# A change to a kernel

A Trainium2 kernel in raw Bass. Each change is traced through the code before it is run; then its result is given, and at the end why.

## The inputs

From the reference program:

~~~python
kernel_name = 'mk_gnn_preln_d2_gnn_r64_05f278'
~~~

The reference program's inputs, by name, type and shape:

~~~text
x: float32 [100000, 64]
src: int32 [50000]
dst: int32 [50000]
edge_type_8: int32 [50000]
L0_gnn_W0: float32 [64, 64]
L0_gnn_b0: float32 [64]
L0_gnn_W1: float32 [64, 64]
L0_gnn_b1: float32 [64]
L0_gnn_W2: float32 [64, 64]
L0_gnn_b2: float32 [64]
L1_gnn_rel_weight: float32 [8, 4, 64, 64]
L1_gnn_attn_vec: float32 [8, 4, 64]
L1_gnn_rel_emb: float32 [8, 64]
~~~

## The kernel

This version passes the check below. Parts that the changes do not touch are left out, as marked.

~~~python
from contextlib import ExitStack
import numpy as np
import concourse.bass as bass
from concourse import mybir
F32 = mybir.dt.float32
BF16 = mybir.dt.bfloat16
I32 = mybir.dt.int32
ALU = mybir.AluOpType
ACT = mybir.ActivationFunctionType
AX = mybir.AxisListType
P = 128
N, E, D, R, H = 100000, 50000, 64, 8, 4
C = 8
EC = -(-E // P)
SC = -(-(EC + 1) // C) * C
assert SC == EC + 1
NCH = SC // C
# ... lines 18 to 26 left out
MW = H * D + 2 * H
# ... lines 28 to 31 left out
def build(nc, x, src, dst, etype, w, b, rel_weight, attn_vec, out):
    with ExitStack() as ctx:
# ... lines 34 to 54 left out
        wblk = sb("wblk", [P, 3, P])
# ... lines 56 to 68 left out
        onehot = sb("onehot", [P, SC, R], BF16)
        cont = sb("cont", [P, SC])
        ends = sb("ends", [P, SC])
        head = sb("head", [P, SC])
        headend = sb("headend", [P, SC])
        owns = sb("owns", [P, SC])
        goes = sb("goes", [P, SC])
# ... lines 76 to 89 left out
        rows64 = rows[:].rearrange("p v c f -> p (v c f)")[:, 0:2 * C * D].rearrange("p (v c f) -> p v c f", v=2, f=D)
# ... lines 91 to 93 left out
        lnq = sb("lnq", [P, 2, 2 * C, D])
# ... lines 95 to 97 left out
        h0 = sb("h0", [P, 2 * C, D])
        hT = sb("hT", [P, 4, P * 4])
# ... lines 100 to 102 left out
        agghead = sb("agghead", [P, C, D])
        last = sb("last", [P, D])
        prod = sb("prod", [P, C, MW])
        dsrc = sb("dsrc", [P, C])
        small = sb("small", [P, 12, SC])
# ... lines 108 to 110 left out
        zbuf = sb("zbuf", [P, C, D])
        scan_g, scan_cont, scan_sum = (prod[:].rearrange("p c f -> p (c f)")[:, n * D * (C + 1):(n + 1) * D * (C + 1)]
                                       for n in range(3))
        by_feature = [a.rearrange("p (f c) -> p f c", c=C + 1) for a in (scan_g, scan_cont, scan_sum)]
        g_in, cont_in, sums = by_feature
        hdb = sb("hdb", [P, C, D])
        hnext = sb("hnext", [P, D])
        hclose = sb("hclose", [P, D])
        score = sb("score", [P, SC, H])
        dots = sb("dots", [P, 2, SC, H])
        smax = sb("smax", [P, SC, H])
        ex4 = sb("ex4", [P, SC, H])
        edge = sb("edge", [P, H])
# ... lines 124 to 146 left out
        bank = [psum(f"bank{i}", [P, 512]) for i in range(8)]
# ... lines 148 to 157 left out
        s_turn, s_turn_sp, s_turn_dve = sem("pool_turn"), sem("sp_turn"), sem("dve_turn")
# ... lines 159 to 163 left out
        for name in ("xc1", "sq1", "var1", "std1", "h0", "z", "hT", "b1", "b2", "b3", "o1", "o2", "x1", "xc2", "sq2",
                     "var2", "std2", "o3", "step"):
# ... lines 166 to 169 left out
        for name in ("xc1", "sq1", "var1", "std1", "used", "z", "t_ps", "t", "mm", "relu", "back", "u", "xc2", "sq2",
                     "var2", "std2", "o3", "step", "ready", "tiled", "chain", "head", "head_added", "last", "carry"):
            sems_layer[name] = sem("layer_" + name)
        s_self = [sem(f"self_rows_loaded{s}") for s in range(2)]
        s_ust = [sem(f"slots_stored{s}") for s in range(2)]
        s_map_used = sem("row_numbers_made")
        s_loc = [sem(f"attention_rows_loaded{s}") for s in range(2)]
# ... lines 177 to 183 stand in the diff
        s_x1 = [sem(f"message_x1_loaded{s}") for s in range(2)]
        sm = {}
        for name in ("step", "ohc", "oh_ps", "oh", "mask_ps", "mask", "sources", "xm", "raw", "rawsb", "squares", "log",
                     "norms", "tanh_in", "tanh", "ln", "scaled", "agg", "aggsq", "upd", "updsq", "head", "headstep",
                     "o", "chain_end", "carry"):
# ... lines 189 to 192 left out
        def dense_view(t, first):
            return t[first:first + (ND - 1) * NB, :].rearrange("(k p r) f -> k p r f", p=P, r=DC)
        def dense_last(t, first):
            return t[first + (ND - 1) * NB:first + N, :].rearrange("(p r) f -> p r f", r=DC)
# ... lines 197 to 204 left out
        class Marks:
            def __init__(self, eng, semaphore):
                self.eng, self.semaphore, self.base, self.n = eng, semaphore, 0, 0
            def __call__(self, ins):
                self.n += 1
                ins.then_inc(self.semaphore, 1)
                return self.n
            def wait(self, mark):
                self.eng.wait_ge(self.semaphore, self.base + mark)
            def restart(self, base):
                self.base, self.n = base, 0
        class Steps:
            def __init__(self, eng, semaphore):
                self.eng, self.semaphore, self.base, self.n = eng, semaphore, 0, 0
            def __call__(self, ins):
                self.n += 1
                ins.then_inc(self.semaphore, 1)
                self.eng.wait_ge(self.semaphore, self.base + self.n)
            def restart(self, base):
                self.base, self.n = base, 0
        def bc(ap, shape):
            return ap.broadcast_to(shape)
# ... lines 227 to 232 left out
        def used(q, i, s):
# ... lines 234 to 238 left out
        def load_self(sp, L, i, s):
            t = 2 * i + s
            if L > 0 or not (isinstance(t, int) and t < 2):
                sp.wait_ge(sems_layer["used"], at_turn(L, t) - 1)
                if L == 2:
                    sp.wait_ge(sems_layer["u"], at_turn(L, t) - 1)
            if L == 0:
                sp.dma_start(selfr[:, s, :, :], slots_view(xslot)[:, bass.ds(t * C, C), :]).then_inc(s_self[s], 16)
            else:
                sp.dma_start(selfr[:, s, :, 0:D], slots_view(table[L])[:, bass.ds(t * C, C), :]).then_inc(s_self[s], 16)
                if L == 2:
                    sp.dma_start(xd[:, s, :, :], slots_view(xslot)[:, bass.ds(t * C, C), :]).then_inc(s_self[s], 16)
        def store_slots(sp, L, i, s):
# ... lines 252 to 256 left out
            else:
                sp.wait_ge(sems_layer["u"], at_turn(L, t) + 1)
                sp.dma_start(slots_view(x1slot)[:, bass.ds(t * C, C), :], ox[:, s, :, :]).then_inc(s_ust[s], 16)
# ... lines 260 to 281 left out
        def attention_sp(sp):
            def load(i, s):
                k = 2 * i + s
                t = (NCH - 1) - k
                if not (isinstance(k, int) and k < 2):
                    sp.wait_ge(sa["chain"], k - 1)
                    sp.sem_inc(s_turn_sp, 1)
                sp.dma_start(selfr[:, s, :, 0:D], slots_view(table[3])[:, bass.ds(t * C, C), :]).then_inc(s_loc[s], 16)
            def store(i, s):
                t = (NCH - 1) - (2 * i + s)
                sp.wait_ge(s_rows[s], (used(4, i, s) + 1) * (16 * C))
                sp.sem_inc(s_turn_sp, 1)
                sp.dma_start(slots_view(hsrc)[:, bass.ds(t * C, C), :], rows64[:, s, :, :]).then_inc(s_hst[s], 16)
# ... lines 295 to 305 left out
            for s in range(2):
                sp.wait_ge(s_hst[s], 16 * (NCH // 2 + 1 - s))
            sp.wait_ge(sa["bulk_act"], 5)
            def load_sources(i, s):
                t = 2 * i + s
                if not (isinstance(t, int) and t < 2):
                    sp.wait_ge(sm["sources"], 2 * t - 2)
                    sp.sem_inc(s_turn_sp, 1)
# ... lines 314 to 316 left out
            def load_x1(i, s):
                t = 2 * i + s
                if not (isinstance(t, int) and t < 2):
                    sp.wait_ge(sm["o"], t - 1)
                    sp.sem_inc(s_turn_sp, 1)
                sp.dma_start(selfr[:, s, :, 0:D], slots_view(x1slot)[:, bass.ds(t * C, C), :]).then_inc(s_x1[s], 16)
# ... lines 323 to 328 left out
            with sp.Fori(1, NCH // 2 - 1) as i:
# ... lines 330 to 334 left out
            load_x1(NCH // 2 - 1, 1)
            load_x1(NCH // 2, 0)
        def attention_pool(pool, gather_pass, stage):
            for s in range(2):
                pool.wait_ge(s_ust[s], dmas(2, NCH // 2 + 1 - s, s))
# ... lines 340 to 346 stand in the diff
            def head_parts(t, s, m=C):
                if m == C:
                    pool.wait_ge(sm["agg"], t + 1)
                else:
                    pool.wait_ge(sm["chain_end"], 1)
                pool.sem_inc(s_turn, 1)
                for half in range(2):
                    n = min(C // 2, m - half * C // 2)
                    count = HEADSTEPS * t + half * HEADSTEPS // 2
                    def then(ins, k):
                        ins.then_inc(sm["headstep"], 1)
                        pool.wait_ge(sm["headstep"], count + k)
                        pool.sem_inc(s_turn, 1)
# ... lines 360 to 365 left out
                    ins = nc.gpsimd.tensor_tensor(headsum[:], headsum[:], headpart[:, 0, :], ALU.add)
                    then(ins, 4)
                nc.gpsimd.sem_inc(sm["head"], 1)
            def scatter(i, s):
# ... lines 370 to 375 left out
                pool.sem_inc(s_turn, 1)
# ... lines 377 to 387 left out
            with pool.Fori(2, NCH // 2) as i:
                for s in range(2):
                    head_parts(2 * i + s, s)
                    scatter(i - 1, s)
            head_parts(NCH - 1, 0, m=C - 1)
            scatter(NCH // 2 - 1, 0)
            scatter(NCH // 2 - 1, 1)
            scatter(NCH // 2, 0)
# ... lines 396 to 471 stand in the diff
            def ready(ins):
                ops[0] += 1
                ins.then_inc(sa["bulk_op"], 1)
            def after_act():
                acts[0] += 1
                dve.wait_ge(sa["bulk_act"], acts[0])
            a2, b2, ab = small[:, 0, :], small[:, 1, :], small[:, 2, :]
            v = [small[:, n, :] for n in range(12)]
            def log_factor(norm2, into):
                ready(nc.vector.tensor_scalar(v[9], norm2, SQ_FLOOR, None, ALU.max))
                after_act()
                link(nc.vector.tensor_scalar(v[9], v[10], CURV ** 0.5, MIN_NORM, ALU.mult, ALU.max))
                ready(nc.vector.tensor_scalar(v[9], v[9], 1.0 - 1e-5, None, ALU.min))
# ... lines 485 to 525 left out
            link(nc.vector.tensor_scalar(v[10], dstf[:], dstf[:, EC - 1:EC], None, ALU.is_equal))
            link(nc.vector.tensor_scalar(v[10], v[10], BIG, -BIG, ALU.mult, ALU.add))
            for h in range(H):
                for part, value, m, mask in ((0, edge[:, h:h + 1], carryt, v[9]), (1, dots[:, 0, 0, h:h + 1], carrym, v[10])):
                    ready(nc.vector.tensor_scalar(diag[:], ident[:], value, None, ALU.mult))
                    link(nc.vector.tensor_scalar(pen[:], m[:], BIG, -BIG, ALU.mult, ALU.add))
                    acts[0] += 0
                    dve.wait_ge(sa["bulk_pe"], 2 * h + part + 1)
                    link(nc.vector.tensor_tensor(pen[:], pen[:], bank[5][:, 0:P], ALU.add))
                    link(nc.vector.tensor_reduce(hpart[:, part:part + 1], pen[:], AX.X, ALU.max))
                for part, mask in ((0, v[9]), (1, v[10])):
                    link(nc.vector.scalar_tensor_tensor(dots[:, 0, :, h], mask, hpart[:, part:part + 1], dots[:, 0, :, h],
                                                        ALU.add, ALU.max))
# ... lines 539 to 563 stand in the diff
                act.wait_ge(sa["bulk_op"], 2 * n + 2)
                nc.scalar.activation(small[:, 10, :], small[:, 9, :], ACT.Ln, bias=1.0, scale=1.0).then_inc(sa["bulk_ln"], 1)
                act.wait_ge(sa["bulk_ln"], n + 1)
                nc.scalar.activation(small[:, 11, :], small[:, 9, :], ACT.Ln, bias=1.0, scale=-1.0).then_inc(sa["bulk_act"], 1)
            act.wait_ge(sa["bulk_op"], 4 + 2 * H + 1)
            nc.scalar.activation(ex4[:, 0:EC, :], score[:, 0:EC, :], ACT.Exp).then_inc(sa["bulk_act"], 1)
        def score_pe(pe):
            def turn(i, s, k):
                pe.wait_ge(s_rows[s], (used(4, i, s) + 1) * (16 * C))
                if not (isinstance(k, int) and k == 0):
# ... lines 574 to 587 stand in the diff
                                               hT[:, a, q * P:(q + 1) * P], avblk[:], start=True, stop=True)
                ins.then_inc(sa["dots"], 1)
            pe.wait_ge(sa["seed"], 1)
            nc.tensor.matmul(bank[5][:, 0:D], carryt[:], last[:], start=True, stop=True).then_inc(sa["seed_ps"], 1)
            turn(0, 0, 0)
            turn(0, 1, 1)
            with pe.Fori(1, NCH // 2) as i:
# ... lines 595 to 597 left out
            for n in range(2 * H):
                pe.wait_ge(sa["bulk_op"], 4 + n + 1)
                nc.tensor.matmul(bank[5][:, 0:P], ones[:], diag[:], start=True, stop=True).then_inc(sa["bulk_pe"], 1)
        MASKS = 8
        def message_pe(pe):
# ... lines 603 to 610 left out
            def mask(t, n):
                half, q = n // 4, n % 4
                if n == 0:
                    pe.wait_ge(sm["oh"], t + 1)
# ... lines 615 to 627 left out
            def chunk(i, s, last_mask=False, last_chunk=False):
                t = 2 * i + s
                for c in range(C):
                    pe.wait_ge(sm["xm"], t * C + c + 1)
                    if c % 2 == 0 and not (isinstance(t, int) and t == 0):
# ... lines 633 to 638 left out
                    if last_chunk:
                        continue
                    if c == 1:
                        one_hots(t + 1)
                    if c == 6:
                        sources(i + s, 1 - s)
# ... lines 645 to 651 stand in the diff
            sources(0, 0)
            chunk(0, 0)
            chunk(0, 1)
            with pe.Fori(1, NCH // 2) as i:
                chunk(i, 0)
                chunk(i, 1)
            chunk(NCH // 2, 0, last_chunk=True)
# ... lines 659 to 661 left out
        def message_act(act):
            def one_hots_in(t):
                nc.scalar.copy(ohc.rearrange("p (c r) -> p c r", r=R), onehot[:, bass.ds(t * C, C), :]).then_inc(sm["ohc"], 1)
            def one_hots_out(t):
                act.wait_ge(sm["oh_ps"], t + 1)
                nc.scalar.copy(ohT, bank[2][:].bitcast(BF16)[0:R, :]).then_inc(sm["oh"], 1)
            def mask_out(t, n):
# ... lines 669 to 672 left out
                nc.scalar.copy(masks[:, q, 512 * half:512 * half + 512], bank[2 + n % 2][:]).then_inc(sm["mask"], 1)
            def raw_out(t, m):
# ... lines 675 to 679 left out
                nc.scalar.copy(rawsb[:, 2 * m:2 * m + 2, :], bk).then_inc(sm["rawsb"], 1)
            def turn(t, stages="AB", ahead=2):
# ... lines 682 to 686 left out
                nc.scalar.activation(norms, norms, ACT.Exp, scale=0.5).then_inc(sm["norms"], 1)
# ... lines 688 to 703 left out
                if "A" in stages:
                    act.wait_ge(sm["agg"], t + 1)
                    nc.scalar.activation(sqa, aggs_now(t)[:, :, 0:H * D], ACT.Square).then_inc(sm["aggsq"], 1)
# ... lines 707 to 747 left out
        def message_dve(dve):
# ... lines 749 to 771 left out
            def turn(i, s, t, stages="ABC", ahead=True, first=False, last_chunk=False):
# ... lines 773 to 782 left out
                else:
                    dve.sem_inc(sm["squares"], 1)
# ... lines 785 to 879 left out
                if A:
                    dve.wait_ge(sm["scaled"], t + 1)
                    n = C - 1 if last_chunk else C
                    for c in range(n):
                        if c == 0 and first:
                            ins = V.tensor_copy(mine[:, 0, :], prod[:, 0, :])
                        else:
                            before = other[:, C - 1, :] if c == 0 else mine[:, c - 1, :]
                            ins = V.scalar_tensor_tensor(mine[:, c, :], before, cont[:, bass.ds(t * C + c, 1)], prod[:, c, :],
# ... lines 889 to 929 left out
            per = done.n - start
# ... lines 931 to 941 left out
        def _(sp):
# ... lines 943 to 976 left out
        def _(pool):
# ... lines 978 to 1022 left out
            def scatter_map(i, s):
# ... lines 1024 to 1027 left out
                nc.gpsimd.tensor_copy(datar[:, s, :, :], slotdata[:, bass.ds(k * C, C), :]).then_inc(s_idxr, 1)
                pool.wait_ge(s_idxr, NCH + 2 * k + 2)
                pool.sem_inc(s_turn, 1)
# ... lines 1031 to 1043 left out
            for L in range(3):
# ... lines 1045 to 1053 left out
                def free(i, s, L=L):
# ... lines 1055 to 1057 left out
                    return [(sems_layer["used"], at_turn(L, k) - 1)]
# ... lines 1059 to 1064 left out
        def layer_dve(dve, L):
# ... lines 1066 to 1068 left out
            def norm_first(i, s):
                t = 2 * i + s
                g, own = rows[:, s, :, 0:D], selfr[:, s, :, 0:D]
                dve.wait_ge(s_rows[s], (used(1, i, s) + 1) * (16 * C))
# ... lines 1073 to 1078 left out
                V.scalar_tensor_tensor(lnc[:, 0, C:2 * C, :], bc(lns[:, 0, C:2 * C, :], [P, C, D]), -1.0 / D,
                                       own, ALU.mult, ALU.add).then_inc(sl["xc1"], 1)
            def norm_second(i, s):
                t = 2 * i + s
                cols = bass.ds(t * C, C)
# ... lines 1084 to 1086 left out
                V.tensor_reduce(lnv[:, 0, :, 0], lnq[:, 0, :, :], AX.X, ALU.add).then_inc(sl["var1"], 1)
# ... lines 1088 to 1090 left out
                V.tensor_copy(row_of_src[:, cols], tmp[:, 0:C]).then_inc(s_map_used, 1)
            def norm_third(i, s):
# ... lines 1093 to 1100 left out
                V.scalar_tensor_tensor(g_in[:, :, 1:].rearrange("p f c -> p c f"), lnc[:, 0, 0:C, :], 0.0,
                                       bc(lnr[:, 0, 0:C, :], [P, C, D]), ALU.max, ALU.mult).then_inc(sl["used"], 1)
# ... lines 1103 to 1106 left out
                dve.wait_ge(sl["used"], t + 1)
            def running_sum(i, s, last_chunk=False):
                t = 2 * i + s
                n = at_turn(L, t)
                dve.wait_ge(sl["tiled"], n + 1)
                if not (isinstance(n, int) and n == 0):
                    dve.wait_ge(sl["head"], n)
                V.tensor_tensor_scan(scan_sum, scan_cont, scan_g, 0.0, ALU.mult, ALU.add).then_inc(sl["chain"], 1)
                dve.wait_ge(sl["chain"], n + 1)
                if last_chunk:
                    V.tensor_copy(last[:], sums[:, :, C - 1]).then_inc(sl["last"], 1)
                    dve.wait_ge(sl["carry"], L + 1)
                    m = done(V.tensor_copy(sums[:, :, C], bank[6][:, 0:D]))
                    done.wait(m)
                else:
                    done(V.tensor_copy(g_in[:, :, 0], sums[:, :, C]))
            def layer_input(i, s):
                t = 2 * i + s
                n = at_turn(L, t)
                own = h0[:, C:2 * C, :] if L == 0 else selfr[:, s, :, 0:D]
                if L > 0:
                    dve.wait_ge(s_self[s], dmas(L, i + 1, s))
                if L > 0 or not (isinstance(t, int) and t == 0):
                    dve.wait_ge(sl["t_ps"], n)
                m = done(V.tensor_tensor(zbuf[:], sums[:, :, 1:].rearrange("p f c -> p c f"), own, ALU.add))
                done.wait(m)
                if L > 0:
                    dve.sem_inc(sl["used"], 1)
                db = dis[:, bass.ds(t * C, C)].rearrange("p (c k) -> p c k", k=1)
                V.tensor_tensor(zbuf[:], zbuf[:], bc(db, [P, C, D]), ALU.mult).then_inc(sl["z"], 1)
            def rows_first(i, s):
# ... lines 1138 to 1143 left out
                if L < 2:
                    db = dis[:, bass.ds(t * C, C)].rearrange("p (c k) -> p c k", k=1)
                    V.tensor_tensor(o1[:, s, :, :], back, bc(db, [P, C, D]), ALU.mult).then_inc(sl["u"], 1)
# ... lines 1147 to 1154 left out
                V.tensor_reduce(lnv[:, 1, 0:C, 0], lnq[:, 1, 0:C, :], AX.X, ALU.add).then_inc(sl["var2"], 1)
            def rows_second(i, s):
                t = 2 * i + s
                dve.wait_ge(sl["std2"], t + 1)
                m = done(V.reciprocal(lnr[:, 1, 0:C, 0], lnd[:, 1, 0:C, 0]))
                done.wait(m)
                V.scalar_tensor_tensor(o3[:, s, :, :], lnc[:, 1, 0:C, :], 0.0, bc(lnr[:, 1, 0:C, :], [P, C, D]),
                                       ALU.max, ALU.mult).then_inc(sl["o3"], 1)
            def turn(i, s, before=True, after=True):
                behind, ahead = (i + s - 1, 1 - s), (i + s, 1 - s)
                if L == 0:
                    if after:
                        norm_first(*ahead)
                    running_sum(i, s, last_chunk=not after)
                    layer_input(i, s)
                    if after:
                        norm_second(*ahead)
                    if before:
                        rows_first(*behind)
# ... lines 1174 to 1185 stand in the diff
                V.memset(scan_cont, 0.0)
            m = done(V.memset(scan_g, 0.0))
            done.wait(m)
            dve.sem_inc(sl["ready"], 1)
            if L == 0:
# ... lines 1191 to 1193 left out
            turn(0, 0, before=False)
            turn(0, 1)
            start = done.n
            done.restart(base + start)
            turn(1, 0)
            per = done.n
            turn(1, 1)
            with dve.Fori(2, NCH // 2) as i:
                for s in range(2):
                    done.restart(base + start + (2 * i + s - 2) * per)
                    turn(i, s)
# ... lines 1205 to 1210 stand in the diff
            layer_base[L + 1] = done.base + done.n
        prep_counts = {}
        def link_small(dve):
            return Steps(dve, s_prep)
        def prep_dve(dve):
            link = link_small(dve)
            nc.vector.memset(wblk[:], 0.0).then_inc(s_pad, 1)
# ... lines 1218 to 1220 left out
            nc.vector.memset(hdb[:], 0.0)
# ... lines 1222 to 1226 left out
            dve.wait_ge(s_in, 16 * (6 + 1 + 2 + R + 12))
# ... lines 1228 to 1250 left out
            nc.vector.tensor_scalar(tmp2[:, 0:1], dstf[:, EC - 1:EC], 1.0, None, ALU.mult).then_inc(s_prepdiag, 1)
# ... lines 1252 to 1262 left out
            nc.vector.tensor_scalar(tmp2[:, 0:1], cnt[:, EC - 1:EC], 1.0, None, ALU.mult).then_inc(s_prepdiag, 1)
# ... lines 1264 to 1280 left out
        def _(dve):
            prep_dve(dve)
            link = Steps(dve, sems_dense["step"])
# ... lines 1284 to 1288 left out
            def normalised_in(i, u):
                xk = dense_x[u][:, :, 0:D]
                dve.wait_ge(s_xd[u], (i // 3 + 1 if isinstance(i, int) else j_of(i, u)) * 16)
# ... lines 1292 to 1294 left out
            def variance_in(i):
                dve.wait_ge(sd["sq1"], i + 1)
                nc.vector.tensor_reduce(lnv[:, 0, :, 0], lnq[:, 0, :, :], AX.X, ALU.add).then_inc(sd["var1"], 1)
            def hidden_in(i):
# ... lines 1299 to 1302 left out
                nc.vector.scalar_tensor_tensor(h0[:], lnc[:, 0, :, :], 0.0, bc(lnr[:, 0, :, :], [P, DC, D]),
                                               ALU.max, ALU.mult).then_inc(sd["h0"], 1)
# ... lines 1305 to 1307 left out
            def turn(i, u, before=True, here=True, after=True):
                if before:
                    if not (isinstance(i, int) and i < 2):
                        dve.wait_ge(s_dst3, (i - 1) * 32)
                    for a in range(2):
                        dve.wait_ge(sd["b3"], 2 * i - 1 + a)
                        nc.vector.tensor_tensor(half(dx, a), from_bank(6 + a), half(dense_x[(u + 2) % 3], a)[:, :, 0:D],
                                                ALU.add).then_inc(sd["x1"], 1)
                    dve.wait_ge(sd["x1"], 2 * i)
                    link(nc.vector.tensor_reduce(lns[:, 1, :, 0], dx, AX.X, ALU.add))
                    nc.vector.scalar_tensor_tensor(lnc[:, 1, :, :], bc(lns[:, 1, :, :], [P, DC, D]), -1.0 / D, dx,
                                                   ALU.mult, ALU.add).then_inc(sd["xc2"], 1)
                if after:
                    normalised_in(i + 1, (u + 1) % 3)
                if before:
                    dve.wait_ge(sd["sq2"], i)
                    nc.vector.tensor_reduce(lnv[:, 1, :, 0], lnq[:, 1, :, :], AX.X, ALU.add).then_inc(sd["var2"], 1)
                if after:
                    variance_in(i + 1)
                if here:
                    if not (isinstance(i, int) and i == 0):
                        dve.wait_ge(s_dst1, i * 16)
                    for a in range(2):
                        dve.wait_ge(sd["b1"], 2 * i + a + 1)
                        nc.vector.tensor_copy(half(d1, a), from_bank(2 + a)).then_inc(sd["o1"], 1)
                if before:
                    dve.wait_ge(sd["std2"], i)
                    link(nc.vector.reciprocal(lnr[:, 1, :, 0], lnd[:, 1, :, 0]))
                    nc.vector.scalar_tensor_tensor(d3, lnc[:, 1, :, :], 0.0, bc(lnr[:, 1, :, :], [P, DC, D]),
                                                   ALU.max, ALU.mult).then_inc(sd["o3"], 1)
                if after:
                    hidden_in(i + 1)
# ... lines 1340 to 1346 left out
            per = link.n - start
# ... lines 1348 to 1363 left out
        def _(act):
# ... lines 1365 to 1370 left out
            def hidden(i, m):
                l, a = m // 2, m % 2
                act.wait_ge(sd["z"], 8 * i + m + 1)
                if l == 0:
                    nc.scalar.copy(hT[:, 2 * a, :], bank[a][:]).then_inc(sd["hT"], 1)
                else:
                    nc.scalar.activation(hT[:, 2 * a + l % 2, :], bank[a][:], ACT.Relu, bias=bcol[:, l - 1:l]) \
                        .then_inc(sd["hT"], 1)
            def squares_of(i, n):
                act.wait_ge(sd[f"xc{n + 1}"], i + 1)
                nc.scalar.activation(lnq[:, n, :, :], lnc[:, n, :, :], ACT.Square).then_inc(sd[f"sq{n + 1}"], 1)
            def deviation_of(i, n):
                act.wait_ge(sd[f"var{n + 1}"], i + 1)
                nc.scalar.activation(lnd[:, n, :, 0], lnv[:, n, :, 0], ACT.Sqrt, bias=epsln[:], scale=1.0 / D) \
                    .then_inc(sd[f"std{n + 1}"], 1)
# ... lines 1386 to 1394 left out
            def turn(i, u, before=True, here=True, after=True, loads=True):
                if here:
                    for m in range(4):
                        hidden(i, m)
                if before:
                    squares_of(i - 1, 1)
                    store(i - 1, dx, out, 0, s_dst3)
                if loads:
                    load(i + 2, (u + 2) % 3)
                if here:
                    hidden(i, 4)
                if after:
                    squares_of(i + 1, 0)
                if before:
                    deviation_of(i - 1, 1)
                if here:
                    hidden(i, 5)
                if after:
                    deviation_of(i + 1, 0)
                if here:
                    act.wait_ge(sd["o1"], 2 * i + 2)
                    store(i, d1, table[1], SLOTS, s_dst1)
                    hidden(i, 6)
                    rows2(i, 0)
                    hidden(i, 7)
                    rows2(i, 1)
                if before:
                    act.wait_ge(sd["o3"], i)
                    store(i - 1, d3, table[3], SLOTS, s_dst3)
                if here:
                    act.wait_ge(sd["o2"], 2 * i + 2)
                    store(i, d2, table[2], SLOTS, s_dst2)
# ... lines 1427 to 1440 left out
            for L in range(3):
                def operands(i, s):
                    t = 2 * i + s
                    n = at_turn(L, t)
                    if isinstance(t, int) and t == 0:
                        act.wait_ge(sl["ready"], L + 1)
                    else:
                        act.wait_ge(sl["chain"], n)
                    flags = cont[:, bass.ds(t * C, C)].rearrange("p (k c) -> p k c", k=1).broadcast_to([P, D, C])
                    ins = nc.scalar.copy(cont_in[:, :, 1:], flags)
                    if L > 0:
                        act.wait_ge(s_rows[s], (used(1 + L, i, s) + 1) * (16 * C))
                        ins = nc.scalar.copy(g_in[:, :, 1:].rearrange("p f c -> p c f"), rows[:, s, :, 0:D])
                    ins.then_inc(sl["tiled"], 1)
                def head_part(t):
                    n = at_turn(L, t)
                    act.wait_ge(sl["chain"], n + 1)
                    if not (isinstance(n, int) and n == 0):
                        act.wait_ge(sl["head_added"], n)
                    for c in range(C):
                        ins = nc.scalar.activation(agghead[:, c, :], sums[:, :, 1 + c], ACT.Copy,
                                                   scale=headend[:, bass.ds(t * C + c, 1)])
                    ins.then_inc(sl["head"], 1)
                def through_layer(t, between=None):
                    n = at_turn(L, t)
                    act.wait_ge(sl["t_ps"], n + 1)
                    nc.scalar.copy(hT[:, 0, :], bank[0][:]).then_inc(sl["t"], 1)
                    if between:
                        between()
                    act.wait_ge(sl["mm"], n + 1)
                    nc.scalar.activation(hT[:, 1, :], bank[1][:], ACT.Relu, bias=bcol[:, L:L + 1]).then_inc(sl["relu"], 1)
                def squares_of(t, which):
                    act.wait_ge(sl[f"xc{which + 1}"], t + 1)
                    m = C if which else 2 * C
                    nc.scalar.activation(lnq[:, which, 0:m, :], lnc[:, which, 0:m, :], ACT.Square) \
                        .then_inc(sl[f"sq{which + 1}"], 1)
                def deviation_of(t, which):
                    act.wait_ge(sl[f"var{which + 1}"], t + 1)
                    m = C if which else 2 * C
                    nc.scalar.activation(lnd[:, which, 0:m, 0], lnv[:, which, 0:m, 0], ACT.Sqrt, bias=epsln[:],
# ... lines 1481 to 1494 stand in the diff
                layer_turn(0, 0, before=False)
                layer_turn(0, 1)
                with act.Fori(1, NCH // 2) as i:
                    layer_turn(i, 0)
                    layer_turn(i, 1)
                layer_turn(NCH // 2, 0, after=False)
                if L == 2:
                    squares_of(NCH - 1, 1)
                    deviation_of(NCH - 1, 1)
# ... lines 1504 to 1506 left out
        def _(pe):
# ... lines 1508 to 1518 left out
            def dense_layers(i, first=False):
                pe.wait_ge(sd["h0"], i + 1)
# ... lines 1521 to 1526 left out
                for l in range(4):
                    for a in range(2):
                        now = hT[:, 2 * a + l % 2, :]
                        pe.wait_ge(sd["hT"], 8 * i + 2 * l + a + 1)
                        if l < 3:
                            nc.tensor.matmul(bank[a][:], wblk[:, l, :], now, start=True, stop=True).then_inc(sd["z"], 1)
# ... lines 1533 to 1540 left out
            for L in range(3):
                def layer_b(t, first_chunk=False, last_chunk=False):
                    n = at_turn(L, t)
                    def add_heads():
                        pe.wait_ge(sl["head"], n + 1)
                        for c in range(C):
                            ins = nc.tensor.matmul(bank[6][:, 0:D], ident[:], agghead[:, c, :],
                                                   start=first_chunk and c == 0, stop=False)
                        ins.then_inc(sl["head_added"], 1)
                    if last_chunk:
                        add_heads()
                        pe.wait_ge(sl["last"], L + 1)
                        nc.tensor.matmul(bank[6][:, 0:D], carrym[:], last[:], start=False, stop=True) \
                            .then_inc(sl["carry"], 1)
# ... lines 1555 to 1564 stand in the diff
                    transposes(bank[4], lambda q: hT[:, 1, q * P:(q + 1) * P]).then_inc(sl["back"], 1)
                layer_b(0, first_chunk=True)
                with pe.Fori(1, NCH - 1) as t:
                    layer_b(t)
                layer_b(NCH - 1, last_chunk=True)
# ... lines 1570 to 1592 left out
~~~

## The check

Each version is built for the chip and then run in the instruction-level simulator with its race detector on. The run must end, and the outputs must be finite and agree with the reference within bounds. A version can fail by a data race, a semaphore race, a deadlock, NaN or inf, wrong values, a read of memory that it has not written, or a refusal by the build. The simulator fills memory that was never written with NaN and refuses most reads of bytes that still belong to an earlier tile.

## Change 1, to the kernel above

~~~diff
--- before.py
+++ after.py
@@ -177,7 +177,7 @@
         s_hst = [sem(f"hsrc_stored{s}") for s in range(2)]
         s_out = [sem(f"out_scattered{s}") for s in range(2)]
         sa = {}
-        for name in ("step", "bulk", "chain", "hd", "sq", "ps_t", "t", "dots", "used", "seed", "seed_ps", "bulk_pe",
+        for name in ("step", "bulk", "chain", "ready", "tiled", "hd", "read", "sq", "ps_t", "t", "dots", "used", "seed", "seed_ps", "bulk_pe",
                      "bulk_op", "bulk_act", "bulk_ln"):
             sa[name] = sem("score_" + name)
         s_src = [sem(f"message_sources_loaded{s}") for s in range(2)]
@@ -340,7 +340,7 @@
             def free(i, s):
                 if isinstance(i, int) and i == 0:
                     return [(sems_layer["used"], 3 * NCH)]
-                return [(sa["used"], 2 * i + s - 1), (s_hst[s], 16 * i)]
+                return [(sa["used"], 2 * i + s - 1), (sa["ps_t"], 2 * i + s - 1), (s_hst[s], 16 * i)]
             gather_pass(4, row_of_src, table[3], D, ROWS - 1, free, reverse=True, ring=rows64)
             for s in range(2):
                 pool.wait_ge(s_rows[s], used(5, 0, s) * (16 * C))
@@ -396,76 +396,89 @@
             for s in range(2):
                 pool.wait_ge(s_out[s], (NCH // 2 + 1 - s) * 16 * C)
         def score_dve(dve):
-            link = Steps(dve, sa["step"])
-            PER = C + 5
-            def turn(i, s, k):
+            done = Marks(dve, sa["step"])
+            V = nc.vector
+            g_in, _, sums = by_feature
+            products = agghead[:]
+            dot_parts = h0[:].rearrange("p c f -> p (c f)")[:, 0:2 * C * R * H].rearrange("p (a c r h) -> p a c r h", a=2, r=R, h=H)
+            def destinations(i, s, first=False):
+                k = 2 * i + s
                 t = (NCH - 1) - k
-                cols = bass.ds(t * C, C)
-                first = isinstance(k, int) and k == 0
-                g = rows64[:, s, :, :]
                 own = selfr[:, s, :, 0:D]
                 dve.wait_ge(s_loc[s], 16 * (i + 1))
                 dve.sem_inc(s_turn_dve, 1)
                 if first:
-                    nc.vector.tensor_scalar(last[:], own[:, C - 1, :], owns[:, EC:SC], None, ALU.mult).then_inc(sa["seed"], 1)
+                    V.tensor_scalar(last[:], own[:, C - 1, :], owns[:, EC:SC], None, ALU.mult).then_inc(sa["seed"], 1)
                     dve.wait_ge(sa["seed_ps"], 1)
-                    link(nc.vector.tensor_copy(hnext[:], bank[5][:, 0:D]))
-                    link(nc.vector.tensor_scalar(edge[:, 0:1], owns[:, EC:SC], -1.0, 1.0, ALU.mult, ALU.add))
-                    link(nc.vector.scalar_tensor_tensor(hclose[:], hnext[:], edge[:, 0:1], last[:], ALU.mult, ALU.add))
-                ob = owns[:, cols].rearrange("p (c k) -> p c k", k=1)
-                link(nc.vector.tensor_tensor(prod[:, :, 0:D], own, bc(ob, [P, C, D]), ALU.mult))
-                for c in range(C):
-                    ins = nc.vector.scalar_tensor_tensor(prod[:, c, 0:D], hclose[:], head[:, bass.ds(t * C + c, 1)],
-                                                         prod[:, c, 0:D], ALU.mult, ALU.add)
-                link(ins)
+                    m = done(V.tensor_copy(hnext[:], bank[5][:, 0:D]))
+                    m = done(V.tensor_scalar(edge[:, 0:1], owns[:, EC:SC], -1.0, 1.0, ALU.mult, ALU.add))
+                    done.wait(m)
+                    V.scalar_tensor_tensor(hclose[:], hnext[:], edge[:, 0:1], last[:], ALU.mult, ALU.add) \
+                        .then_inc(sa["ready"], 1)
+                ob = owns[:, bass.ds(t * C, C)].rearrange("p (c k) -> p c k", k=1)
+                m = done(V.tensor_tensor(g_in[:, :, 0:C].rearrange("p f c -> p c f"), own, bc(ob, [P, C, D]), ALU.mult))
+                dve.wait_ge(sa["tiled"], k + 1)
+                done.wait(m)
+                m = done(V.tensor_tensor(g_in[:, :, 0:C], g_in[:, :, 0:C], zbuf[:].rearrange("p c f -> p f c"), ALU.add))
+                done.wait(m)
+                if first:
+                    m = done(V.tensor_copy(g_in[:, :, C - 1], hnext[:]))
+                    done.wait(m)
                 if not first:
-                    dve.wait_ge(sa["ps_t"], k)
-                    dve.wait_ge(sa["sq"], k)
-                columns = range(C - 2, -1, -1) if first else range(C - 1, -1, -1)
-                for c in columns:
-                    behind = hnext[:] if c == columns[0] else hdb[:, c + 1, :]
-                    ins = nc.vector.scalar_tensor_tensor(hdb[:, c, :], behind, goes[:, bass.ds(t * C + c, 1)],
-                                                         prod[:, c, 0:D], ALU.mult, ALU.add)
-                    if c > 0:
-                        link(ins)
-                ins.then_inc(sa["chain"], 1)
+                    dve.wait_ge(sa["hd"], k)
+                V.tensor_tensor_scan(scan_sum[:, ::-1], scan_cont[:, ::-1], scan_g[:, ::-1], 0.0, ALU.mult, ALU.add) \
+                    .then_inc(sa["chain"], 1)
                 dve.wait_ge(sa["chain"], k + 1)
+                done(V.tensor_copy(g_in[:, :, C], sums[:, :, 0]))
+            def edges(i, s, ahead=True):
+                k = 2 * i + s
+                cols = bass.ds(((NCH - 1) - k) * C, C)
                 dve.wait_ge(s_rows[s], (used(4, i, s) + 1) * (16 * C))
-                nc.vector.tensor_copy(hnext[:], hdb[:, 0, :])
-                link(nc.vector.tensor_tensor(prod[:, :, 0:D], g, hdb[:], ALU.mult))
-                nc.vector.tensor_reduce(small[:, 2, cols], prod[:, :, 0:D], AX.X, ALU.add)
+                dve.wait_ge(sa["hd"], k + 1)
+                dve.sem_inc(s_turn_dve, 1)
+                m = done(V.tensor_tensor(products, rows64[:, s, :, :], hdb[:], ALU.mult))
+                done.wait(m)
+                dve.sem_inc(s_turn_dve, 1)
+                done(V.tensor_reduce(small[:, 2, cols], products, AX.X, ALU.add))
+                if ahead:
+                    destinations(i + s, 1 - s)
                 dve.wait_ge(sa["sq"], k + 1)
-                nc.vector.tensor_reduce(small[:, 0:2, cols], lnq[:, 0, :, :].rearrange("p (a c) f -> p a c f", a=2), AX.X,
-                                        ALU.add)
+                dve.sem_inc(s_turn_dve, 1)
+                V.tensor_reduce(small[:, 0:2, cols], lnq[:, 0, :, :].rearrange("p (a c) f -> p a c f", a=2), AX.X,
+                                ALU.add).then_inc(sa["used"], 1)
                 dve.wait_ge(sa["dots"], k + 1)
-                oh = onehot[:, cols, :].rearrange("p c (r k) -> p (c r) k", k=1)
                 for a in range(2):
-                    ins = nc.vector.tensor_tensor(prod[:, :, 64 + 32 * a:96 + 32 * a].rearrange("p c (r h) -> p c r h", h=H),
-                                                  bank[2][:, 256 * a:256 * a + 256].rearrange("p (c r h) -> p c r h", r=R, h=H),
-                                                  bc(onehot[:, cols, :].rearrange("p c (r k) -> p c r k", k=1), [P, C, R, H]),
-                                                  ALU.mult)
-                link(ins)
+                    m = done(V.tensor_tensor(dot_parts[:, a, :, :, :],
+                                             bank[2][:, 256 * a:256 * a + 256].rearrange("p (c r h) -> p c r h", r=R, h=H),
+                                             bc(onehot[:, cols, :].rearrange("p c (r k) -> p c r k", k=1), [P, C, R, H]),
+                                             ALU.mult))
+                done.wait(m)
+                dve.sem_inc(sa["read"], 1)
                 for a in range(2):
-                    ins = nc.vector.tensor_reduce(dots[:, a, cols, :],
-                                                  prod[:, :, 64 + 32 * a:96 + 32 * a].rearrange("p c (r h) -> p c h r", h=H),
-                                                  AX.X, ALU.add)
-                ins.then_inc(sa["used"], 1)
-                dve.wait_ge(sa["used"], k + 1)
-            link.restart(0)
+                    m = done(V.tensor_reduce(dots[:, a, cols, :], dot_parts[:, a, :, :, :].rearrange("p c r h -> p c h r"),
+                                             AX.X, ALU.add))
+                return m
             dve.wait_ge(sems_layer["o3"], NCH)
-            turn(0, 0, 0)
-            start = link.n
-            link.restart(start)
-            turn(0, 1, 1)
-            per = link.n
-            with dve.Fori(1, NCH // 2) as i:
+            m = done(V.memset(scan_g, 0.0))
+            m = done(V.memset(scan_cont, 0.0))
+            done.wait(m)
+            dve.sem_inc(sa["ready"], 1)
+            destinations(0, 0, first=True)
+            edges(0, 0)
+            edges(0, 1)
+            start = done.n
+            done.restart(start)
+            edges(1, 0)
+            per = done.n
+            edges(1, 1)
+            with dve.Fori(2, NCH // 2) as i:
                 for s in range(2):
-                    link.restart(start + (2 * i + s - 1) * per)
-                    turn(i, s, 2 * i + s)
-                    assert link.n == per
-            link.restart(start + (NCH - 2) * per)
-            turn(NCH // 2, 0, NCH - 1)
-            assert link.n == per
+                    done.restart(start + (2 * i + s - 2) * per)
+                    edges(i, s)
+                    assert done.n == per
+            done.restart(start + (NCH - 3) * per)
+            done.wait(edges(NCH // 2, 0, ahead=False))
+            dve.wait_ge(sa["used"], NCH)
             link = Steps(dve, sa["bulk"])
             acts = [0]
             ops = [0]
@@ -539,25 +552,45 @@
             ready(nc.vector.tensor_tensor(score[:, 0:EC, :], score[:, 0:EC, :], dots[:, 0, 0:EC, :], ALU.subtract))
             after_act()
         def score_act(act):
-            def turn(i, s, k):
+            _, cont_in, sums = by_feature
+            def operands(k):
+                t = (NCH - 1) - k
+                if isinstance(k, int) and k == 0:
+                    act.wait_ge(sa["ready"], 2)
+                else:
+                    act.wait_ge(sa["chain"], k)
+                for c in range(C):
+                    nc.scalar.activation(zbuf[:, c, :], hclose[:], ACT.Copy, scale=head[:, bass.ds(t * C + c, 1)])
+                flags = goes[:, bass.ds(t * C, C)].rearrange("p (k c) -> p k c", k=1).broadcast_to([P, D, C])
+                nc.scalar.copy(cont_in[:, :, 0:C], flags).then_inc(sa["tiled"], 1)
+            def destinations_out(k):
+                act.wait_ge(sa["chain"], k + 1)
+                nc.scalar.copy(hdb[:], sums[:, :, 0:C].rearrange("p f c -> p c f")).then_inc(sa["hd"], 1)
+            def turn(i, s, ahead=2):
+                k = 2 * i + s
                 act.wait_ge(s_rows[s], (used(4, i, s) + 1) * (16 * C))
+                if not (isinstance(k, int) and k == 0):
+                    act.wait_ge(sa["used"], k)
                 nc.scalar.activation(lnq[:, 0, 0:C, :], rows64[:, s, :, :], ACT.Square)
-                act.wait_ge(sa["chain"], k + 1)
                 nc.scalar.activation(lnq[:, 0, C:2 * C, :], hdb[:], ACT.Square).then_inc(sa["sq"], 1)
                 act.wait_ge(sa["ps_t"], k + 1)
                 nc.scalar.copy(hT[:, 0, :], bank[0][:])
                 nc.scalar.copy(hT[:, 1, :], bank[1][:]).then_inc(sa["t"], 1)
-            def turn_at(i, s):
-                k = 2 * i + s
-                if not (isinstance(k, int) and k == 0):
-                    act.wait_ge(sa["used"], k)
-                turn(i, s, k)
-            turn_at(0, 0)
-            turn_at(0, 1)
-            with act.Fori(1, NCH // 2) as i:
-                turn_at(i, 0)
-                turn_at(i, 1)
-            turn_at(NCH // 2, 0)
+                if ahead >= 1:
+                    destinations_out(k + 1)
+                if ahead >= 2:
+                    operands(k + 2)
+            operands(0)
+            destinations_out(0)
+            operands(1)
+            turn(0, 0)
+            turn(0, 1)
+            with act.Fori(1, NCH // 2 - 1) as i:
+                turn(i, 0)
+                turn(i, 1)
+            turn(NCH // 2 - 1, 0)
+            turn(NCH // 2 - 1, 1, ahead=1)
+            turn(NCH // 2, 0, ahead=0)
             for n in range(2):
                 act.wait_ge(sa["bulk_op"], 2 * n + 1)
                 nc.scalar.activation(small[:, 10, :], small[:, 9, :], ACT.Sqrt).then_inc(sa["bulk_act"], 1)
@@ -574,14 +607,14 @@
                     pe.wait_ge(sa["t"], k)
                 for q in range(4):
                     nc.tensor.transpose(bank[0][:, q * P:(q + 1) * P], rows64[:, s, 2 * q:2 * q + 2, :].rearrange("p c f -> p (c f)"), ident[:])
-                pe.wait_ge(sa["chain"], k + 1)
+                pe.wait_ge(sa["hd"], k + 1)
                 for q in range(4):
                     ins = nc.tensor.transpose(bank[1][:, q * P:(q + 1) * P],
                                               hdb[:, 2 * q:2 * q + 2, :].rearrange("p c f -> p (c f)"), ident[:])
                 ins.then_inc(sa["ps_t"], 1)
                 pe.wait_ge(sa["t"], k + 1)
                 if not (isinstance(k, int) and k == 0):
-                    pe.wait_ge(sa["used"], k)
+                    pe.wait_ge(sa["read"], k)
                 for a in range(2):
                     for q in range(4):
                         ins = nc.tensor.matmul(bank[2][:, 256 * a + 64 * q:256 * a + 64 * q + 64],
@@ -645,7 +678,7 @@
                     for n in {2: (0, 1), 4: (2, 3), 5: (4, 5), 6: (6,), 7: (7,)}.get(c, ()):
                         mask(t + 1, n)
             pe.wait_ge(sa["bulk_act"], 5)
-            pe.wait_ge(sa["used"], NCH)
+            pe.wait_ge(sa["read"], NCH)
             one_hots(0)
             for n in range(MASKS):
                 mask(0, n)
@@ -1174,12 +1207,12 @@
                     if after:
                         norm_third(*ahead)
                 else:
+                    running_sum(i, s, last_chunk=not after)
+                    layer_input(i, s)
+                    if L == 2 and not (isinstance(i, int) and i == 0):
+                        rows_second(i - 1, s)
                     if before:
                         rows_first(*behind)
-                    running_sum(i, s, last_chunk=not after)
-                    layer_input(i, s)
-                    if before and L == 2:
-                        rows_second(*behind)
             base = layer_base[L]
             done.restart(base)
             if L == 0:
@@ -1205,6 +1238,8 @@
                     assert done.n == per
             done.restart(base + start + (NCH - 3) * per)
             turn(NCH // 2, 0, after=False)
+            if L == 2:
+                rows_second(NCH // 2 - 1, 1)
             rows_first(NCH // 2, 0)
             if L == 2:
                 rows_second(NCH // 2, 0)
@@ -1481,14 +1516,18 @@
                                          scale=1.0 / D).then_inc(sl[f"std{which + 1}"], 1)
                 def layer_turn(i, s, before=True, after=True):
                     t = 2 * i + s
-                    if L == 2 and before:
-                        squares_of(t - 1, 1)
-                        deviation_of(t - 1, 1)
                     operands(i, s)
                     if L == 0 and after:
                         squares_of(t + 1, 0)
                     head_part(t)
-                    through_layer(t, (lambda: deviation_of(t + 1, 0)) if L == 0 and after else None)
+                    between = None
+                    if L == 0 and after:
+                        between = lambda: deviation_of(t + 1, 0)
+                    if L == 2 and before:
+                        between = lambda: squares_of(t - 1, 1)
+                    through_layer(t, between)
+                    if L == 2 and before:
+                        deviation_of(t - 1, 1)
                 if L == 0:
                     squares_of(0, 0)
                     deviation_of(0, 0)
@@ -1555,10 +1594,10 @@
                     pe.wait_ge(sl["z"], n + 1)
                     transposes(bank[0], lambda q: zbuf[:, 2 * q:2 * q + 2, :].rearrange("p c f -> p (c f)")) \
                         .then_inc(sl["t_ps"], 1)
+                    pe.wait_ge(sl["t"], n + 1)
+                    nc.tensor.matmul(bank[1][:], wblk[:, L, :], hT[:, 0, :], start=True, stop=True).then_inc(sl["mm"], 1)
                     if not last_chunk:
                         add_heads()
-                    pe.wait_ge(sl["t"], n + 1)
-                    nc.tensor.matmul(bank[1][:], wblk[:, L, :], hT[:, 0, :], start=True, stop=True).then_inc(sl["mm"], 1)
                     pe.wait_ge(sl["relu"], n + 1)
                     if not (isinstance(n, int) and n == 0):
                         pe.wait_ge(sl["u"], n)
~~~

### Trace

1. The diff, in order.
- `sa` gains `ready`, `tiled`, `read`.
- The pool's `free` for gather 4 adds a wait on `ps_t`.
- `score_dve` is rewritten: a reversed scan over `prod` views, `agghead` for products, `h0` for dot parts, and `used` and `read` split.
- `score_act` builds `zbuf` and `cont_in` and copies `sums` to `hdb`.
- `score_pe` waits on `hd` and `read`; `message_pe` waits on `read`.
- Layers 1 and 2 on DVE: `running_sum` and `layer_input` move before `rows_first`, and `rows_second` goes a turn later in layer 2.
- The layer ACT moves `squares_of` into `between` and `deviation_of` to the turn's end.
- The layer PE issues the bank 1 matmul before `add_heads`.

2. Sizes. EC = 391, SC = 392, NCH = 49, so k runs 0..48. `prod` holds 8*264 = 2112 fp32 and three scans need 3*576 = 1728. `h0` holds 1024 and `dot_parts` needs 512. `products` is [P,8,64], exactly `agghead`. No tile is added.

3. Does the reversed scan compute the old recurrence? Per feature, c = 8 is visited first: `cont` there is 0 from the memset and `g_in[:, :, C]` is the carry, so the state becomes the carry. Then c = 7 gives goes*carry + g, down to c = 0, whose sum is copied to `g_in[:, :, C]`. In the first chunk the carry is 0 and column 7 is overwritten with `hnext`, so c = 6 gets hnext*goes + g, as the old chain did. Old `hdb[:, 7]` was not written there; now it is `hnext`, feeding only padding column 391, while scores use `0:EC`. A step of -1 is a pattern the engine accepts (the Trainium skill's VectorE page lists step ±1).

4. New read: `goes[:, 391]`, which the old `range(C - 2, -1, -1)` skipped. Is it written? The lines that fill `goes` are left out; sibling tiles `owns`, `head` and `cont` are all read at 391. This stays a small open risk.

5. Start-up values. DVE memsets, waits, `sem_inc(ready)` makes 1; `hclose` with `then_inc` makes 2. ACT `operands(0)` waits for 2, writes `zbuf` and `cont_in`, tiled = 1. DVE waits tiled 1, scans, chain = 1. ACT `destinations_out(0)` sets hd = 1; `operands(1)` waits chain 1 and sets tiled 2. DVE `edges(0,0)` waits hd 1. PE waits hd 1, sets ps_t 1; ACT sets t 1 and then waits chain 2. DVE reaches `destinations(1)` without needing sq or dots, so chain 2 comes. No cycle.

6. Middle trip k. Could `hdb` be overwritten while read? `destinations_out(k+1)` follows ps_t >= k+1 (PE done) and chain >= k+2; scan k+1 is issued after `done.wait` on the products of k. ACT's own square precedes it on a strict FIFO queue. `sums`: scan k waits hd >= k, so copy k-1 has finished. `zbuf` and `cont_in`: `operands(k+2)` waits chain k+2, after the add (awaited) and scan of k+1. All are ordered.

7. `used` moved earlier; who relied on its old place? Gather k waits used >= k-1: the reduce of k-2 waited for sq, and the DVE products were awaited. PE's read of `rows64` is no longer implied, and the added `ps_t` wait covers it. `lnq` rewriting waits used >= k, carried by the reduce itself. Bank 2 is protected by `read`, incremented after `done.wait` on both multiplies; PE waits `read` >= k. `hT`: ps_t of k follows the matmuls of k-1, and the skill's TensorE page says matmuls complete in program order. `selfr` reload waits chain >= k-1, after the own-row read.

8. Counts. `per` is 1+1+3+2+2 = 9 marks. Static turns cover k = 0, 1 in `start`; loop base start + (k-2)*9; the tail at k = 48 uses 46*9 = (NCH-3)*per. ACT: loop i 1..22 ends at k = 45 with operands(47); k = 46 makes operands(48); k = 47 only copies out 48. The end waits the last dots mark and used = 49; tiled and hd both reach 49.

9. Borrowed buffers at phase start. `agghead`: the last `add_heads` precedes the carry matmul, whose semaphore DVE awaited. `zbuf`: o3 = 49 depends on back of t = 48, which follows its transposes. `h0` is read as own rows only in layer 0. Closed.

10. Layer 2, turn t: scan t, input t, `rows_second(t-2)`, `rows_first(t-1)`. At t = 2: rows_second(0), rows_first(1). At t = 48: rows_second(46), rows_first(47), then 47, first 48, second 48. Each runs once, with per measured at t = 2 including `rows_second`. ACT turn t: squares(t-1) waits xc2 >= t, which DVE gives after z of t; back(t-1) needs the ReLU of t-1 and u of t-2, both already done. Then deviation(t-1) waits var2 >= t, following sq2. `lnd` is overwritten only after the reciprocal of t-2, which precedes var2 of t-1. `lnv` is overwritten after std2 >= t-1 was awaited. `lnc` is overwritten after the o3 op of t-2 on DVE's in-order queue and after sq2 of t-2.

11. Does delaying o3 block SP? `load_self(t)` waits used and u of t-2, both met by turn t-1. o3(t) now comes in turn t+2, after `s_self` of t+2. If SP waits for o3(t) before load t+2, a cycle forms. The o3 store and the SP loop order are left out, so the printed lines show no cycle. With the load first, store(t-2) needs only turn t, and a slot wait in `rows_first(t)` would find o3(t-2) already issued.

12. PE layer: t depends on t_ps only; `head` was signalled earlier by ACT. `back(t)` waits u >= n, from rows_first(t-1) in turn t after z(t). No cycle.

13. Weighing: every printed dependency closes. The riskiest new access is ACT's write of `hdb` while DVE reads it, closed by `act.wait_ge(sa["chain"], k + 1)`. What remains are the unseen SP order and `goes` column 391. The forecast is a pass, with deadlock the leading alternative.

Verdict before the run: it passes the check (chance of passing: 71 in 100).

### Result

The version failed with a data race.

~~~text
RaceCondition: Single-core race (core 0)
READ(hdb) without proper synchronization with prior op WRITE(hdb) which is Activation instruction #2853, but this READ is only synchronized with Activation instructions through #2852.
Prior Instruction I-6225 : ACT TensorCopy wait:S[score_chain]>=1 out=[dt.float32@hdb_set:[[512, 128], [1, 512]]] in=[dt.float32@prod_set+1152:[[2112, 128], [1, 8], [9, 64]]]  update:S[score_hd]++1
Current Instruction I-6238 : ACT Activation out=[dt.float32@lnq_set+512:[[2048, 128], [1, 512]]] in=[dt.float32@hdb_set:[[512, 128], [1, 512]], 0, 1, 0] func=ActivationFunctionType.Square  update:S[score_sq]++1
~~~

## Trying a fix

The message names a read after write inside one engine: the `TensorCopy` I-6225, Activation instruction #2853, writes `hdb` and updates `score_hd`; the `Square` I-6238 reads `hdb` while synchronised only through #2852. Both belong to `score_act`. `destinations_out(0)` waits `chain` 1 and copies `sums` to `hdb`; `operands(1)` follows, then `turn(0, 0)`, whose second `Square` reads `hdb`. The waits between name `chain` and `s_rows`, never `hd`. The change deleted `act.wait_ge(sa["chain"], k + 1)` there when the writer moved from DVE to ACT, and queue order does not cover a completed write. Step 6 treats only overwriting. The repair must make ACT await its own copy: `hd` at `k + 1`, immediately before the read, covers every turn. The other printed ACT results are read across engines, through `tiled`, `sq` or `t`.

~~~diff
--- before.py
+++ after.py
@@ -573,4 +573,5 @@
                     act.wait_ge(sa["used"], k)
                 nc.scalar.activation(lnq[:, 0, 0:C, :], rows64[:, s, :, :], ACT.Square)
+                act.wait_ge(sa["hd"], k + 1)
                 nc.scalar.activation(lnq[:, 0, C:2 * C, :], hdb[:], ACT.Square).then_inc(sa["sq"], 1)
                 act.wait_ge(sa["ps_t"], k + 1)
~~~

Before turn k, `destinations_out(k)` has been queued, so `hd` reaches k + 1 without help from anything later; turn 48 needs 49, the final count. The next increment is queued by ACT after this wait, so neither a cycle nor a semaphore race appears. No space is added. The left-out SP lines, padding column 391 of `goes` and the handover of borrowed buffers to the message phase could still hide a second fault, but a pass is likelier. Chance of passing: 80 in 100.

The patched version failed with a data race.

~~~text
RaceCondition: Single-core race (core 0)
WRITE(hdb) without proper synchronization with prior op READ(hdb) which is Activation instruction #2864, but this WRITE is only synchronized with Activation instructions through #2862.
Prior Instruction I-6239 : ACT Activation wait:S[score_hd]>=1 out=[dt.float32@lnq_set+512:[[2048, 128], [1, 512]]] in=[dt.float32@hdb_set:[[512, 128], [1, 512]], 0, 1, 0] func=ActivationFunctionType.Square  update:S[score_sq]++1
Current Instruction I-6244 : ACT TensorCopy wait:S[score_chain]>=2 out=[dt.float32@hdb_set:[[512, 128], [1, 512]]] in=[dt.float32@prod_set+1152:[[2112, 128], [1, 8], [9, 64]]]  update:S[score_hd]++1
~~~

### A second try, on top of the first

The first race is gone: I-6239 now waits `score_hd` at 1, so that cause held. Another, which it hid, now shows, in the opposite direction. I-6239, Activation instruction #2864, is the `Square` of turn 0 reading `hdb`; I-6244 is the copy of `destinations_out(1)` overwriting `hdb`, synchronised only through #2862. Between them ACT waits `ps_t` 1 and `chain` 2. PE raises `ps_t` after waiting `hd`, not `sq`; DVE reaches scan 1 inside `edges(0, 0)` before its wait on `sq` 1. Neither vouches for the `Square`, and step 6 was wrong to rest that on ACT's queue. ACT must await `sq` at `k + 1` before `destinations_out(k + 1)`. The other overwrites in the turns of `score_act` are covered: `lnq` by `used`, `zbuf` and `cont_in` by `chain`, `hT` by `ps_t`.

~~~diff
--- before.py
+++ after.py
@@ -579,4 +579,5 @@
                 nc.scalar.copy(hT[:, 1, :], bank[1][:]).then_inc(sa["t"], 1)
                 if ahead >= 1:
+                    act.wait_ge(sa["sq"], k + 1)
                     destinations_out(k + 1)
                 if ahead >= 2:
~~~

The `Square` raises `sq` to k + 1, and ACT has passed its waits on `s_rows`, `used` and `hd` before it reaches the new wait, so the new wait closes no cycle; the next increment comes from ACT after it. On DVE, each later `done.wait` covers the earlier unawaited carry copy and reductions before `sums`, `agghead` or `h0` is rewritten. Layers 0 to 2 have already run clean. Column 391 of `goes` and the handover to the message phase remain unproved, but a pass is likelier. Chance of passing: 80 in 100.

The patched version passed the check.

The run confirms both orders together; the first try alone ended the read race, and the second wait was not run alone, nor the patched version on a chip. The waits cure both faults and keep the change. The price is that each Square of `hdb` now waits until the copy it reads has finished, and each later copy waits until the Square before it has finished. "through `tiled`, `sq` or `t`" is too narrow: printed layer results also go through `head` and `relu`, and `small` through `bulk_act`.

## Why change 1 failed

The rule is the checker's, from both messages: a read after a write, or a write after a read, by two compute instructions on ACT needs a wait or an explicit drain that proves the earlier one finished; queue order is no proof.

Before the change DVE wrote `hdb`. The read was protected by ACT's `act.wait_ge(sa["chain"], k + 1)` and the overwrite by DVE's `dve.wait_ge(sa["sq"], k)`; the diff removes both. In later turns `used` at k proves `hd` only at k, one short.

Chip harm is unclear. The Trainium skill's VectorE page measures stale same-engine reads, including a ScalarE accumulator case, and one intervening DVE op removes the DVE case. Here at least one other ACT instruction intervenes before the read, ten at k = 0; neither of the two ACT orders was run on a chip.

The trace in hindsight. Step 6 went wrong. "ACT's own square precedes it on a strict FIFO queue" treats queue order as completion order, and the step asked only whether `hdb` could be overwritten while read. The opposite direction was never asked. Step 5 even listed ACT's order, `destinations_out(0)`, `operands(1)`, then the `t` of its first turn, and left the Squares between them out.

The diff showed both: `-                act.wait_ge(sa["chain"], k + 1)` and `-                    dve.wait_ge(sa["sq"], k)` go, the writer of `hdb` moves from DVE to ACT, and DVE and PE gain waits on `hd` while ACT gains none. Neither removed wait was followed.

Step 6's "All are ordered" is thus false in both directions, and step 13's "every printed dependency closes" falls with it. Step 10 also gives queue order as a reason for `lnc`; the passing run reports no race there, so its conclusion held in that run. The risks left in steps 4 and 11, `goes` at 391 and the SP order, stand unchanged in the patched version, which passed.

To carry over. When a change moves the writer of a buffer onto an engine that also reads it, check that some wait on this engine, direct or through another engine's semaphore, proves the write finished before its read, and its read finished before the next write; FIFO order did not count as that here.
